# A change to a kernel

A Trainium2 kernel in raw Bass. Each change is traced through the code before it is run; then its result is given, and at the end why.

## The inputs

From the reference program:

~~~python
kernel_name = 'mk_metaformer_d2_conv_nchw256_r4_a02302'
~~~

The reference program's inputs, by name, type and shape:

~~~text
x: float32 [16, 64, 16, 16]
L0_conv_ca_w1: float32 [4, 64]
L0_conv_ca_b1: float32 [4]
L0_conv_ca_w2: float32 [64, 4]
L0_conv_ca_b2: float32 [64]
L0_conv_sa_w: float32 [1, 64, 3, 3]
L0_conv_sa_b: float32 [1]
L0_conv_tp_w1: float32 [4, 64]
L0_conv_tp_b1: float32 [4]
L0_conv_tp_w2: float32 [1, 4]
L0_conv_tp_b2: float32 [1]
L0_ffn_router_w: float32 [8, 64]
L0_ffn_w1: float32 [8, 64, 64]
L0_ffn_b1: float32 [8, 64]
L0_ffn_w2: float32 [8, 64, 64]
L0_ffn_b2: float32 [8, 64]
L1_conv_Wq: float32 [128, 64]
L1_conv_bq: float32 [128]
L1_conv_Wk: float32 [16, 64]
L1_conv_bk: float32 [16]
L1_conv_Wv: float32 [16, 64]
L1_conv_bv: float32 [16]
L1_conv_Wo: float32 [64, 128]
L1_conv_bo: float32 [64]
L1_ffn_Wr: float32 [64, 8]
L1_ffn_br: float32 [8]
L1_ffn_W1: float32 [8, 64, 64]
L1_ffn_b1: float32 [8, 64]
L1_ffn_g1: float32 [8, 64]
L1_ffn_be1: float32 [8, 64]
L1_ffn_m1: float32 [8, 64]
L1_ffn_v1: float32 [8, 64]
L1_ffn_W2: float32 [8, 64, 64]
L1_ffn_b2: float32 [8, 64]
L1_ffn_g2: float32 [8, 64]
L1_ffn_be2: float32 [8, 64]
L1_ffn_m2: float32 [8, 64]
L1_ffn_v2: float32 [8, 64]
L1_ffn_Wo: float32 [8, 64, 64]
L1_ffn_bo: float32 [8, 64]
~~~

## The kernel

This version passes the check below. Parts that the changes do not touch are left out, as marked.

~~~python
from contextlib import ExitStack
import numpy as np
import concourse.bass as bass
from concourse import mybir
F32 = mybir.dt.float32
F32R = mybir.dt.float32r
F16 = mybir.dt.float16
ALU = mybir.AluOpType
ACT = mybir.ActivationFunctionType
AX_X = mybir.AxisListType.X
P = 128
C = 64
B, H, W = 16, 16, 16
N = H * W
HALVES = 2
BH = B // HALVES
COLS = BH * N
Q = 512
NQ = COLS // Q
CR = 4
TAPS = 9
E = 8
PAIRS = E // 2
HEADS, KD = 8, 16
PITCH = W + 1
MAP = PITCH * (H + 1)
LEAD = PITCH + 1
FLAT = BH * MAP
VALUE_BITS = 23
STEP = 256.0
SCALE = STEP * 2 ** 20
TOP = STEP * 2 ** VALUE_BITS
QUANT = 0.85
POS = np.float32(QUANT) * np.float32(C * N - 1)
LOW = int(np.floor(POS))
W_HIGH = float(np.float32(POS - np.floor(POS)))
W_LOW = float(np.float32(1) - np.float32(W_HIGH))
RANK = C * N - LOW
GROUP = 8
ACT_COLS = 1024
DVE_COLS = COLS - ACT_COLS
# ... lines 42 to 54 left out
AT = {}
NCOL = 0
# ... lines 57 to 60 left out
EARLY = SPLIT0
def metaformer_kernel(nc, x_dram, weights_dram, out_dram):
    ctx = ExitStack()
    with ctx:
        def sb(name, shape, dt=F32):
            return ctx.enter_context(nc.sbuf_tensor(name, shape, dt))
        def sem(name):
            return ctx.enter_context(nc.semaphore(name))
        WT = sb("weights", [P, NCOL])
        def w(name, rows=slice(0, P), cols=None):
            a, b = AT[name]
            if cols is not None:
                a, b = a + cols.start, a + cols.stop
            return WT[rows, a:b]
        X = sb("x_resid", [P, COLS])
        HID = sb("hidden_of_all_tokens", [P, BH * COLS])
        QX, QT, SW, REL, AB, SQ, XC, RS = (HID[:, i * COLS:(i + 1) * COLS] for i in range(BH))
        T = sb("x_normed", [P, COLS])
        S = sb("x_split", [P, HALVES, COLS], F32R)
        ident_r = sb("ident_r", [P, P], F32R)
        PADDED = sb("taps_padded", [18, FLAT + 2 * LEAD])
        SHIFTED = sb("taps_shifted", [18, FLAT])
        TH = sb("threshold_hidden", [40, COLS])
        U = sb("gated_x", [P, COLS])
        pooled = sb("pooled", [P, BH])
        ca_h = sb("channel_hidden", [8, BH])
        CW = sb("channel_weights", [P, BH])
# ... lines 88 to 97 left out
        flag = sb("upper_is_next", [P, 1])
        gt = sb("quantile", [P, 1])
        gt8 = sb("quantile_spread", [P, BH])
        neg_gt = sb("neg_quantile", [P, BH])
        WH = sb("weights_high", [P, SPLIT1 - SPLIT0], F32R)
        WL = sb("weights_low", [P, SPLIT1 - SPLIT0], F32R)
        router2 = sb("router_parts", [P, 2 * E], F32R)
        f_wr2 = sb("f_router_parts", [P, 2 * E], F32R)
        def part(tile, name, rows=slice(0, P), cols=None):
            a, b = (n - SPLIT0 for n in AT[name])
            if cols is not None:
                a, b = a + cols.start, a + cols.stop
            return tile[rows, a:b]
        TILES = B * N // P
        logits = sb("logits", [P, TILES, E])
        best = sb("best_logit", [P, TILES])
        second = sb("second_logit", [P, TILES])
        is_best = sb("is_best", [P, TILES, E])
        is_second = sb("is_second", [P, TILES, E])
        key = sb("tie_key", [P, TILES, E])
        key_max = sb("tie_key_max", [P, TILES])
        lead = sb("share_lead", [P, TILES])
        share1 = sb("best_share", [P, TILES])
        share2 = sb("second_share", [P, TILES])
        combine = sb("combine", [P, TILES, E])
        combine2 = sb("combine_parts", [P, TILES, 2, E], F32R)
        CT = sb("combine_rows", [P, COLS], F32R)
        G, HS, H2 = (t[:, :].rearrange("p (g q) -> p g q", g=PAIRS) for t in (QT, U, QX))
        EKV = REL[0:4 * KD, :]
        EKVT = AB[:, 0:1024]
        MB = AB[:, 1024:2048].rearrange("p (h b c) -> p h b c", h=HALVES, b=BH)
        BD = H2.rearrange("p g (b n) -> p (g b) n", n=P)
        Q0 = G[:, 0:2]
        QB = HS
        QS = G[:, 2:4]
        kmax = sb("key_max", [32, BH])
        kbias = sb("key_bias", [32, BH])
        ksum = sb("key_sum", [32, BH])
        krec = sb("key_reciprocal", [32, BH])
        CTX = sb("contexts", [32, BH * 32])
        qmax = sb("query_max", [P, 2, 32])
        qsum = sb("query_sum", [P, 2, 32])
        qrec = sb("query_reciprocal", [P, 2, 32])
        bn_a = sb("bn_scale", [P, 2 * PAIRS])
        bn_c = sb("bn_shift", [P, 2 * PAIRS])
        f_logits = sb("f_logits", [P, 2, E])
        f_max = sb("f_max", [P, 2])
        f_sum = sb("f_sum", [P, 2])
        fT = sb("f_weights_rows", [E, N])
        FW = SW[:, 0:PAIRS * N].rearrange("p (g n) -> p g n", g=PAIRS)
        FB = SW[:, PAIRS * N:(PAIRS + 1) * N]
        H1 = G
        HW = HS
        PS = ctx.enter_context(nc.psum_tensor("ps", [P, 8, Q], F32))
        w_in, x_in, late_in = sem("weights_in"), sem("x_in"), sem("late_weights_in")
        xc_ready, xc_copied, sq_ready, var_ready = sem("xc_ready"), sem("xc_copied"), sem("sq_ready"), sem("var_ready")
        ln_taken, rs_ready, t_ready = sem("ln_taken"), sem("rs_ready"), sem("t_ready")
        abs_ready, q_in, rounded_ready = sem("abs_ready"), sem("quantile_in"), sem("rounded_ready")
        half_ready, bit_ready = sem("half_ready"), sem("bit_ready")
        step_ready, group_ready = sem("step_ready"), sem("group_ready")
        padded_zero, taps_ready, taps_out, th_out, shifted_in = sem("padded_zero"), sem("taps_ready"), sem("taps_out"), sem("th_out"), sem("shifted_in")
        rel_ready, rel_out, sw_ready, sw_out = sem("rel_ready"), sem("rel_out"), sem("sw_ready"), sem("sw_out")
        pooled_ready, ca1_ready, ca1_out, ca2_ready, cw_ready = sem("pooled_ready"), sem("ca1_ready"), sem("ca1_out"), sem("ca2_ready"), sem("cw_ready")
        u_ready, comp_ready = sem("u_ready"), sem("complement_ready")
        thr_ready, dve_counted, act_counted, counted = sem("thr_ready"), sem("dve_counted"), sem("act_counted"), sem("counted")
        chain_v, chain_a, chain_g = sem("vector_chain"), sem("scalar_chain"), sem("gpsimd_chain")
        top_ready, top_counted, above_ready, above_spread = sem("top_ready"), sem("top_counted"), sem("above_ready"), sem("above_spread")
        top_summed, gt_ready, gt_spread = sem("top_summed"), sem("gt_ready"), sem("gt_spread")
        split_high, split_low = sem("split_high"), sem("split_low")
        hi_ready, s_ready = sem("hi_ready"), sem("s_ready")
        logits_ready, top_v, lead_ready, tanh_ready, combine_ready = sem("logits_ready"), sem("top_chain"), sem("lead_ready"), sem("tanh_ready"), sem("combine_ready")
        ct_ready, ct_out, x_added = sem("ct_ready"), sem("ct_out"), sem("x_added")
        z_ready, gelu_done, cb_ready = ([sem(f"{n}{p}") for p in range(PAIRS)] for n in ("z_ready", "gelu_done", "cb_ready"))
        hs_ready, w2_done = ([sem(f"{n}{p}") for p in range(PAIRS)] for n in ("hs_ready", "w2_done"))
        y_taken, top_used = sem("y_taken"), sem("top_used")
        kv_ready, kmax_ready, kb_chain, ek_exp, ek_ready = (sem(n) for n in ("kv_ready", "kmax_ready", "kb_chain", "ek_exp", "ek_ready"))
        krec_ready, v_out, ekt_ready, ekt_out = (sem(n) for n in ("krec_ready", "v_out", "ekt_ready", "ekt_out"))
        q_ready, q_biased, qb_ready, qmax_ready, qsub_ready = (sem(n) for n in ("q_ready", "q_biased", "qb_ready", "qmax_ready", "qsub_ready"))
        qexp_ready, qsum_ready, qrec_ready, qn_ready, qs_ready = (sem(n) for n in ("qexp_ready", "qsum_ready", "qrec_ready", "qn_ready", "qs_ready"))
        cx_ready, cx_out, heads_ready, bd_ready, mb_ready, mb_out = (sem(n) for n in ("cx_ready", "cx_out", "heads_ready", "bd_ready", "mb_ready", "mb_out"))
        a_ready, x3_ready = sem("a_ready"), sem("x3_ready")
        bn_chain, bn_chain2, bn_rs, fl_ready, fl_chain, fe_ready, fw_ready = (sem(n) for n in ("bn_chain", "bn_chain2", "bn_rs", "fl_ready", "fl_chain", "fe_ready", "fw_ready"))
        ft_ready, ft_out, fb_ready, fb_out, bias_added = (sem(n) for n in ("ft_ready", "ft_out", "fb_ready", "fb_out", "bias_added"))
        z1_ready, h1_ready, z2_ready = ([sem(f"{n}{p}") for p in range(PAIRS)] for n in ("z1_ready", "h1_ready", "z2_ready"))
        h2_ready, hw_ready, wo_done = ([sem(f"{n}{p}") for p in range(PAIRS)] for n in ("h2_ready", "hw_ready", "wo_done"))
        x4_ready, rows_zero = sem("x4_ready"), sem("rows_zero")
        diff_ready, mask_ready, gated_ready, x1_ready = sem("diff_ready"), sem("mask_ready"), sem("gated_ready"), sem("x1_ready")
        out_done = sem("out_done")
        def cols(q, n=Q):
            return slice(q * n, (q + 1) * n)
        def maps(ap):
            return ap.rearrange("p (b y x) -> p b y x", b=2, y=H)
        def padded_maps(ap, q):
            return ap[:, 2 * q * MAP:2 * (q + 1) * MAP].rearrange("p (b y x) -> p b y x", b=2, x=PITCH)[:, :, 0:H, 0:W]
        class Chain:
            def __init__(self, eng, s):
                self.eng, self.s, self.n = eng, s, 0
            def __call__(self, ins):
                self.n += 1
                ins.then_inc(self.s, 1)
            def wait(self):
                self.eng.wait_ge(self.s, self.n)
        block = ctx.enter_context(nc.Block())
        def ln_pe_center(pe, n, q, x_wait):
            x_wait(q)
            if 4 * n + q >= 2:
                pe.wait_ge(xc_copied, 4 * n + q - 1)
            if n == 1:
                pe.matmul(PS[:, q % 2], w("center"), X[:, cols(q)], start=True, stop=False)
                pe.wait_ge(gated_ready, q + 1)
                pe.matmul(PS[:, q % 2], w("center"), U[:, cols(q)], start=False, stop=True).then_inc(xc_ready, 1)
            else:
                pe.matmul(PS[:, q % 2], w("center"), X[:, cols(q)], start=True, stop=True).then_inc(xc_ready, 1)
        def ln_pe_var(pe, n, q):
            pe.wait_ge(sq_ready, 4 * n + q + 1)
            if 4 * n + q >= 2:
                pe.wait_ge(ln_taken, 4 * n + q - 1)
            pe.matmul(PS[:, 2 + q % 2], w("mean"), SQ[:, cols(q)], start=True, stop=True).then_inc(var_ready, 1)
        def ln_pe(pe, n, x_wait):
            for q in range(NQ + 1):
                if q < NQ:
                    ln_pe_center(pe, n, q, x_wait)
                if q >= 1:
                    ln_pe_var(pe, n, q - 1)
        def ln_act_square(act, n, q):
            act.wait_ge(xc_copied, 4 * n + q + 1)
            act.activation(SQ[:, cols(q)], XC[:, cols(q)], ACT.Square).then_inc(sq_ready, 1)
        def ln_pool_square(pool, n, q):
            pool.wait_ge(xc_copied, 4 * n + q + 1)
            pool.tensor_tensor(SQ[:, cols(q)], XC[:, cols(q)], XC[:, cols(q)], ALU.mult).then_inc(sq_ready, 1)
        def ln_act_rstd(act, n, q, eps_col):
            act.wait_ge(var_ready, 4 * n + q + 1)
            if n:
                act.wait_ge(t_ready, 4 * n)
            act.activation(RS[:, cols(q)], PS[:, 2 + q % 2], ACT.Ln, bias=w("eps", cols=slice(eps_col, eps_col + 1))).then_inc(ln_taken, 1)
            act.wait_ge(ln_taken, 4 * n + q + 1)
            act.activation(RS[:, cols(q)], RS[:, cols(q)], ACT.Exp, scale=-0.5).then_inc(rs_ready, 1)
        def ln_act(act, n, eps_col):
            for q in range(NQ + 1):
                if q < NQ:
                    ln_act_square(act, n, q)
                if q >= 1:
                    ln_act_rstd(act, n, q - 1, eps_col)
        def ln_dve_copy(dve, n, q):
            dve.wait_ge(xc_ready, 4 * n + q + 1)
            if n:
                dve.wait_ge(t_ready, 4 * n)
            dve.tensor_copy(XC[:, cols(q)], PS[:, q % 2]).then_inc(xc_copied, 1)
        def ln_dve_scale(dve, n, q, t_free=None):
            dve.wait_ge(rs_ready, 4 * n + q + 1)
            dve.wait_ge(xc_copied, 4 * n + q + 1)
            if t_free:
                t_free(q)
            dve.tensor_tensor(T[:, cols(q)], XC[:, cols(q)], RS[:, cols(q)], ALU.mult).then_inc(t_ready, 1)
        def ln_dve(dve, n, t_free=None):
            for q in range(NQ + 2):
                if q < NQ:
                    ln_dve_copy(dve, n, q)
                if q >= 2:
                    ln_dve_scale(dve, n, q - 2, t_free)
        def split_act(act, n, q, s_free=None):
            act.wait_ge(t_ready, 4 * n + q + 1)
            if s_free:
                s_free()
            act.activation(S[0:C, 0, cols(q)], T[0:C, cols(q)], ACT.Copy).then_inc(hi_ready, 1)
            act.activation(S[C:P, 1, cols(q)], T[C:P, cols(q)], ACT.Copy).then_inc(hi_ready, 1)
        def split_dve(dve, n, q):
            for h, (own, other) in enumerate(((slice(0, C), slice(C, P)), (slice(C, P), slice(0, C)))):
                dve.wait_ge(hi_ready, 2 * NQ * (n // 2) + 2 * q + h + 1)
                dve.tensor_tensor(S[other, h, cols(q)], T[own, cols(q)], S[own, h, cols(q)].bitcast(F32),
                                  ALU.subtract).then_inc(s_ready, 1)
        def ln_split_act(act, n, eps_col, s_free=None):
            for q in range(NQ + 1):
                if q < NQ:
                    ln_act_rstd(act, n, q, eps_col)
                if q >= 1:
                    split_act(act, n, q - 1, s_free)
        def ln_split_dve(dve, n, t_free=None):
            for q in range(NQ + 3):
                if q < NQ:
                    ln_dve_copy(dve, n, q)
                if 2 <= q < NQ + 2:
                    ln_dve_scale(dve, n, q - 2, t_free)
                if q >= 3:
                    split_dve(dve, n, q - 3)
        def pair(name, p, tile=None, n=P):
            c = slice(p * n, (p + 1) * n)
            return w(name, cols=c) if tile is None else part(tile, name, cols=c)
        def two_pass(pe, out, name, p, rhs, start=True, stop=True):
            pe.matmul(out, pair(name, p, WH), rhs, start=start, stop=False)
            return pe.matmul(out, pair(name, p, WL), rhs, start=False, stop=stop)
        def after(eng, i):
            return i + 1 if isinstance(i, int) else eng.snap(i + 1)
        def it_values(eng, i):
            i = i if isinstance(i, int) else eng.snap(i)
            return i, after(eng, i)
        def wait_last(eng, s, n):
            if not (isinstance(n, int) and n == 0):
                eng.wait_ge(s, n)
        HIDDEN_BANK = (5, 6, 7, 0)
        AHEAD = 5
        SHARES_AT = 4
        @block.sync
        def _(sp):
            x_v = x_dram.rearrange("(h b) c y x -> h c b (y x)", h=HALVES)
            for h in range(HALVES):
                sp.dma_start(X[h * C:(h + 1) * C, :].rearrange("c (b n) -> c b n", b=BH), x_v[h]).then_inc(x_in, 16)
            sp.dma_start(WT[:, 0:EARLY], weights_dram[:, 0:EARLY]).then_inc(w_in, 16)
            sp.dma_start(WT[:, EARLY:NCOL], weights_dram[:, EARLY:NCOL]).then_inc(late_in, 16)
            sp.wait_ge(abs_ready, NQ)
            for h in range(HALVES):
                for b in range(BH):
                    g = h * C + b * GROUP
                    sp.dma_start(QT[g:g + GROUP, :].rearrange("j (c n) -> j c n", c=C // GROUP),
                                 AB[h * C:(h + 1) * C, b * N:(b + 1) * N]
                                 ).then_inc(q_in, 16)
            sp.wait_ge(taps_out, NQ)
            for dy in range(3):
                for dx in range(3):
                    tap = 3 * dy + dx
                    off = LEAD + (dy - 1) * PITCH + dx - 1
                    sp.dma_start(SHIFTED[tap:18:TAPS, :], PADDED[tap:18:TAPS, off:off + FLAT]).then_inc(shifted_in, 16)
            o_v = out_dram.rearrange("(h b) c y x -> h b c (y x)", h=HALVES)
            with sp.Fori(0, BH) as b0:
                b = sp.snap(b0)
                sp.wait_ge(x4_ready, b + 1)
                for h in range(HALVES):
                    sp.dma_start(o_v[h, bass.ds(b, 1)].rearrange("b c n -> (b c) n"), X[h * C:(h + 1) * C, bass.ds(b * N, N)]).then_inc(out_done, 16)
            sp.wait_ge(out_done, 16 * B)
        @block.tensor
        def _(pe):
            pe.wait_ge(w_in, 16)
            ln_pe(pe, 0, lambda q: pe.wait_ge(x_in, 32))
            for q in range(NQ):
                pe.wait_ge(t_ready, q + 1)
                if q >= 2:
                    pe.wait_ge(th_out, q - 1)
                    pe.wait_ge(taps_out, q - 1)
                pe.matmul(PS[0:40, 4 + q % 2], w("tap_th"), T[:, cols(q)], start=True, stop=True).then_inc(taps_ready, 1)
                pe.wait_ge(th_out, q + 1)
                if q >= 2:
                    pe.wait_ge(rel_out, q - 1)
                pe.matmul(PS[:, 6 + q % 2], w("tp_w2", slice(32, 40)), TH[32:40, cols(q)], start=True, stop=True).then_inc(rel_ready, 1)
            pe.wait_ge(pooled_ready, 1)
            pe.wait_ge(xc_copied, NQ)
            pe.matmul(PS[0:8, 0, 0:BH], w("ca_w1"), pooled[:, :], start=True, stop=True).then_inc(ca1_ready, 1)
            pe.wait_ge(ca1_out, 1)
            pe.matmul(PS[:, 1, 0:BH], w("ca_w2", slice(0, 8)), ca_h[:, :], start=True, stop=True).then_inc(ca2_ready, 1)
            for q in range(NQ):
                pe.wait_ge(shifted_in, 16 * TAPS)
                bank = 4 + q % 4
                if bank < 6:
                    pe.wait_ge(th_out, NQ)
                    pe.wait_ge(taps_out, NQ)
                else:
                    pe.wait_ge(rel_out, NQ)
                pe.matmul(maps(PS[:, bank]), w("tap_sum", slice(0, 18)), padded_maps(SHIFTED, q),
                          start=True, stop=True).then_inc(sw_ready, 1)
            def sum_counts(r):
                pe.wait_ge(dve_counted, r + 1)
                pe.wait_ge(act_counted, r + 1)
                pe.matmul(PS[:, 0, 0:2], group16[:, :], counts[:, :], start=True, stop=True).then_inc(counted, 1)
            pe.wait_ge(group_ready, 1)
            with pe.Fori(0, VALUE_BITS) as r:
                sum_counts(pe.snap(r))
            pe.wait_ge(above_ready, 1)
            pe.wait_ge(cw_ready, 1)
            pe.matmul(PS[:, 1, 0:8], w("group"), above8[:, :], start=True, stop=True).then_inc(above_spread, 1)
            pe.wait_ge(top_counted, 1)
            pe.wait_ge(thr_ready, VALUE_BITS + 1)
            pe.matmul(PS[:, 0, 0:2], group16[:, :], counts[:, :], start=True, stop=True).then_inc(top_summed, 1)
            pe.wait_ge(gt_ready, 1)
            pe.matmul(PS[:, 2, 0:BH], w("mean"), gt8[:, :], start=True, stop=True).then_inc(gt_spread, 1)
            pe.wait_ge(top_used, 1)
            ln_pe(pe, 1, lambda q: None)
            pe.wait_ge(split_low, 2)
            pe.wait_ge(sw_out, NQ)
            def route(q):
                pe.wait_ge(s_ready, 2 * q + 2)
                for j in range(4 * q, 4 * q + 4):
                    for h in range(HALVES):
                        t = 2 * j + h
                        last = pe.matmul(PS[:, 4, 16 * t:16 * t + 16], S[:, h, cols(j, P)], router2[:, :], start=True, stop=True)
                last.then_inc(logits_ready, 1)
            def moe_up(it, n1, p):
                wait_last(pe, gelu_done[p], it)
                two_pass(pe, PS[:, HIDDEN_BANK[p]], "w1", p, S[:, :, bass.ds(it * N, N)]).then_inc(z_ready[p], 1)
            def moe_share(it, n1, p):
                wait_last(pe, hs_ready[(p + 2) % PAIRS], it if p < 2 else n1)
                for h in range(HALVES):
                    last = pe.matmul(PS[:, 1 + p % 2, cols(h, N)], part(WH, "sel", cols=cols(h * PAIRS + p, P)),
                                     CT[:, bass.ds(it * N, N)], start=True, stop=True)
                last.then_inc(cb_ready[p], 1)
            def moe_down(it, n1, p):
                if p == 0:
                    wait_last(pe, y_taken, it)
                pe.wait_ge(hs_ready[p], n1)
                for h in range(HALVES):
                    last = pe.matmul(PS[h * C:(h + 1) * C, 3, 0:N], pair("w2", p, n=C), HS[:, p, cols(h, N)], start=p == 0, stop=p == PAIRS - 1)
                if p == 0:
                    pe.matmul(PS[:, 3, 0:N], part(WH, "b2"), CT[:, bass.ds(it * N, N)], start=False, stop=False)
                    last = pe.matmul(PS[:, 3, 0:N], part(WL, "b2"), CT[:, bass.ds(it * N, N)], start=False, stop=False)
                last.then_inc(w2_done[p], 1)
            def moe_mix(i, up=False, last=False):
                it, n1 = it_values(pe, i)
                n2 = None if last else after(pe, n1)
                ahead = [it + AHEAD, it + AHEAD + 1] if isinstance(it, int) else [pe.snap(it + AHEAD), pe.snap(it + AHEAD + 1)]
                for p in range(PAIRS):
                    if up:
                        moe_up(*ahead, p)
                    if p < 2:
                        moe_share(it, n1, p + 2)
                    elif not last:
                        moe_share(n1, n2, p - 2)
                    moe_down(it, n1, p)
            route(0)
            pe.wait_ge(xc_copied, 2 * NQ)
            for p in range(PAIRS):
                moe_up(0, 1, p)
            for q in range(1, NQ):
                route(q)
            with pe.Fori(1, AHEAD) as i:
                it, n1 = it_values(pe, i)
                for p in range(PAIRS):
                    moe_up(it, n1, p)
            pe.wait_ge(combine_ready, 2)
            pe.wait_ge(ln_taken, 2 * NQ)
            for q in range(NQ):
                for j in range(4 * q, 4 * q + 4):
                    last = pe.transpose(PS[0:32, 1 + q, cols(j % 4, P)], combine2[:, 2 * j:2 * j + 2].rearrange("p t s e -> p (t s e)").bitcast(F32), w("ident"))
                last.then_inc(ct_ready, 1)
            pe.wait_ge(ct_out, NQ)
            moe_share(0, 1, 0)
            moe_share(0, 1, 1)
            for it in range(BH - AHEAD):
                moe_mix(it, up=True)
            with pe.Fori(BH - AHEAD, BH - 1) as i:
                moe_mix(i)
            moe_mix(BH - 1, last=True)
            for p in range(PAIRS):
                pe.wait_ge(gelu_done[p], BH)
                pe.wait_ge(hs_ready[p], BH)
            ln_pe(pe, 2, lambda q: pe.wait_ge(y_taken, 2 * q + 2))
            for q in range(NQ):
                pe.wait_ge(t_ready, 2 * NQ + q + 1)
                if q >= 2:
                    pe.wait_ge(ek_exp, 2 * (q - 1))
                    pe.wait_ge(v_out, q - 1)
                pe.matmul(PS[0:4 * KD, 6 + q % 2], w("wkv"), T[:, cols(q)], start=True, stop=True).then_inc(kv_ready, 1)
            def queries(it):
                if it >= 2:
                    pe.wait_ge(q_biased, it - 1)
                for h in range(HALVES):
                    last = pe.matmul(PS[:, it % 2, cols(h, N)], w("wq", cols=cols(h, P)), T[:, cols(it, N)], start=True, stop=True)
                last.then_inc(q_ready, 1)
            pe.wait_ge(xc_copied, 3 * NQ)
            queries(0)
            queries(1)
            for g in range(2):
                pe.wait_ge(ek_ready, 2 * g + 2)
                pe.wait_ge(v_out, 2 * g + 2)
                for t in range(8):
                    last = pe.transpose(PS[:, 4 + g, cols(t, 4 * KD)], EKV[:, cols(8 * g + t, P)], w("ident", slice(0, 4 * KD), slice(0, 4 * KD)))
                last.then_inc(ekt_ready, 1)
            pe.wait_ge(ln_taken, 3 * NQ)
            for it in range(BH):
                if it % 4 == 0:
                    pe.wait_ge(ekt_out, it // 4 + 1)
                for jj in range(2):
                    tile = (2 * it + jj) * 4 * KD
                    last = pe.matmul(PS[0:32, 2, cols(it, 32)], EKVT[:, tile + 32:tile + 64], EKVT[:, tile:tile + 32], start=jj == 0, stop=jj == 1)
            last.then_inc(cx_ready, 1)
            pe.wait_ge(cx_out, 1)
            for h in range(HALVES):
                last = pe.matmul(PS[:, 3, cols(h, P)], w("to_heads", slice(0, 32), cols(h, P)),
                                 CTX[:, :].rearrange("p (b h d) -> p h b d", b=BH, h=HALVES)[:, h], start=True, stop=True)
            last.then_inc(heads_ready, 1)
            queries(2)
            for h in range(HALVES):
                pe.wait_ge(bd_ready, h + 1)
                for b in range(BH):
                    last = pe.matmul(PS[:, 4 + h, cols(b, C)], BD[:, h * BH + b], w("wo"), start=True, stop=True)
                last.then_inc(mb_ready, 1)
            queries(3)
            pe.wait_ge(mb_out, HALVES)
            pe.wait_ge(ek_exp, BH)
            for it in range(BH):
                pe.wait_ge(qs_ready, it + 1)
                if it >= 2:
                    pe.wait_ge(x3_ready, it - 1)
                for h in range(HALVES):
                    last = pe.matmul(PS[h * C:(h + 1) * C, 6 + it % 2, 0:N], MB[:, h, it], QS[:, it % 2, cols(h, N)], start=True, stop=True)
                last.then_inc(a_ready, 1)
                if it + 4 < BH:
                    queries(it + 4)
            ln_pe(pe, 3, lambda q: pe.wait_ge(x3_ready, 2 * q + 2))
            for jj in range(2):
                for b in range(BH):
                    pe.wait_ge(s_ready, 2 * NQ + 2 * (b // 2) + 2)
                    for h in range(HALVES):
                        last = pe.matmul(PS[:, 4, 16 * jj:16 * jj + 16], S[:, h, cols(2 * b + jj, P)], f_wr2[:, :],
                                         start=b == 0 and h == 0, stop=b == BH - 1 and h == 1)
            last.then_inc(fl_ready, 1)
            pe.wait_ge(fw_ready, 1)
            for jj in range(2):
                last = pe.transpose(PS[0:E, 5, cols(jj, P)], f_logits[:, jj], w("ident"))
            last.then_inc(ft_ready, 1)
            pe.wait_ge(ft_out, 1)
            for p in range(PAIRS):
                pe.matmul(PS[:, 6 + p // 2, cols(p % 2, N)], w("sel", slice(0, E), cols(p, P)), fT[:, :], start=True, stop=True).then_inc(fb_ready, 1)
            pe.wait_ge(fl_chain, 1)
            pe.matmul(PS[:, 4, 0:N], w("f_bo", slice(0, E)), fT[:, :], start=True, stop=True).then_inc(fb_ready, 1)
            def f_up(it, n1, p):
                wait_last(pe, h1_ready[(p + 2) % PAIRS], it if p < 2 else n1)
                two_pass(pe, PS[:, p % 2], "f_w1", p, S[:, :, bass.ds(it * N, N)]).then_inc(z1_ready[p], 1)
            def f_mid(it, n1, p):
                pe.wait_ge(h1_ready[p], n1)
                wait_last(pe, h2_ready[(p + 2) % PAIRS], it if p < 2 else n1)
                pe.matmul(PS[:, 2 + p % 2], pair("f_w2", p), H1[:, p], start=True, stop=True).then_inc(z2_ready[p], 1)
            def f_down(it, n1, p):
                if p == 0:
                    wait_last(pe, x4_ready, it)
                pe.wait_ge(hw_ready[p], n1)
                for h in range(HALVES):
                    last = pe.matmul(PS[h * C:(h + 1) * C, 4, 0:N], pair("f_wo", p, n=C), HW[:, p, cols(h, N)], start=p == 0, stop=p == PAIRS - 1)
                last.then_inc(wo_done[p], 1)
            def f_body(i, last=False):
                it, n1 = it_values(pe, i)
                n2 = None if last else after(pe, n1)
                f_up(it, n1, 2)
                f_mid(it, n1, 1)
                f_down(it, n1, 0)
                f_up(it, n1, 3)
                f_mid(it, n1, 2)
                f_down(it, n1, 1)
                if not last:
                    f_up(n1, n2, 0)
                f_mid(it, n1, 3)
                f_down(it, n1, 2)
                if not last:
                    f_up(n1, n2, 1)
                    f_mid(n1, n2, 0)
                f_down(it, n1, 3)
            pe.wait_ge(ln_taken, 4 * NQ)
            pe.wait_ge(xc_copied, 4 * NQ)
            pe.wait_ge(fb_out, PAIRS + 1)
            f_up(0, 1, 0)
            f_up(0, 1, 1)
            f_mid(0, 1, 0)
            f_body(0)
            with pe.Fori(1, BH - 1) as i:
                f_body(i)
            f_body(BH - 1, last=True)
        @block.scalar
        def _(act):
            act.preload_act_table_set("natural_log_exp_and_others")
            act.wait_ge(w_in, 16)
            ln_act(act, 0, 0)
            for q in range(NQ):
                act.wait_ge(t_ready, q + 1)
                act.activation(AB[:, cols(q)], T[:, cols(q)], ACT.Abs, scale=SCALE).then_inc(abs_ready, 1)
            act.wait_ge(padded_zero, 1)
            for q in range(NQ):
                act.wait_ge(taps_ready, q + 1)
                act.activation(TH[32:40, cols(q)], PS[32:40, 4 + q % 2], ACT.Relu, bias=w("tp_b1", slice(32, 40))).then_inc(th_out, 1)
                act.activation(padded_maps(PADDED[:, LEAD:LEAD + FLAT], q), maps(PS[0:18, 4 + q % 2]), ACT.Copy).then_inc(taps_out, 1)
                act.wait_ge(rel_ready, q + 1)
                act.activation(REL[:, cols(q)], PS[:, 6 + q % 2], ACT.Sigmoid, bias=w("tp_b2")).then_inc(rel_out, 1)
            act.wait_ge(ca1_ready, 1)
            act.activation(ca_h[:, :], PS[0:8, 0, 0:BH], ACT.Relu, bias=w("ca_b1", slice(0, 8)), scale=1.0 / N).then_inc(ca1_out, 1)
            act.wait_ge(ca2_ready, 1)
            act.activation(CW[:, :], PS[:, 1, 0:BH], ACT.Sigmoid, bias=w("ca_b2")).then_inc(cw_ready, 1)
            for q in range(NQ):
                act.wait_ge(sw_ready, q + 1)
                act.activation(SW[:, cols(q)], PS[:, 4 + q % 4], ACT.Sigmoid, bias=w("sa_b")).then_inc(sw_out, 1)
            act.wait_ge(rounded_ready, 1)
            act.wait_ge(var_ready, NQ)
            with act.Fori(0, VALUE_BITS) as r0:
                r = act.snap(r0)
                act.wait_ge(thr_ready, r + 1)
                with nc.allow_low_precision(reason="whole numbers up to 2048"):
                    act.activation(SQ[:, 0:ACT_COLS], QT[:, DVE_COLS:COLS], ACT.Sigmoid, bias=thr[:, 0:1], scale=-1.0,
                                   accum_out=counts[:, 1:2]).then_inc(act_counted, 1)
            act.wait_ge(top_ready, 1)
            with nc.allow_low_precision(reason="whole numbers up to 2048"):
                act.activation(SQ[:, :], QT[:, :], ACT.Sigmoid, bias=thr_top[:, 0:1], scale=-1.0,
                               accum_out=counts[:, 1:2]).then_inc(top_counted, 1)
            for q in range(NQ):
                act.wait_ge(diff_ready, 2 * q + 2)
                act.activation(AB[:, cols(q)], AB[:, cols(q)], ACT.Sigmoid, scale=10.0 / SCALE).then_inc(mask_ready, 1)
            act.preload_act_table_set("natural_log_exp_and_others")
            act.wait_ge(top_counted, 1)
            ln_split_act(act, 1, 1)
            act.preload_act_table(ACT.Gelu)
            def moe_gelu(i):
                it, n1 = it_values(act, i)
                for p in range(PAIRS):
                    act.wait_ge(z_ready[p], n1)
                    act.activation(HID[:, bass.ds(it * COLS + p * Q, Q)], PS[:, HIDDEN_BANK[p]], ACT.Gelu, bias=w("b1", cols=slice(p, p + 1))).then_inc(gelu_done[p], 1)
            with act.Fori(0, SHARES_AT) as i:
                moe_gelu(i)
            act.wait_ge(lead_ready, 1)
            act.activation(lead[:, :], lead[:, :], ACT.Tanh, scale=0.5).then_inc(tanh_ready, 1)
            with act.Fori(SHARES_AT, BH) as i:
                moe_gelu(i)
            act.preload_act_table_set("natural_log_exp_and_others")
            for q in range(NQ + 3):
                if q < NQ:
                    ln_act_square(act, 2, q)
                if 1 <= q <= NQ:
                    ln_act_rstd(act, 2, q - 1, 0)
                if q >= 3:
                    r = q - 3
                    act.wait_ge(kv_ready, r + 1)
                    act.activation(EKV[32:64, cols(r)], PS[32:64, 6 + r % 2], ACT.Identity, bias=w("kv_bias", slice(32, 64))).then_inc(v_out, 1)
                    act.wait_ge(kb_chain, 2 * r + 2)
                    for b in (2 * r, 2 * r + 1):
                        act.activation(EKV[0:32, cols(b, N)], PS[0:32, 6 + r % 2, cols(b % 2, N)], ACT.Exp, bias=kbias[:, b:b + 1],
                                       accum_out=ksum[:, b:b + 1]).then_inc(ek_exp, 1)
            def queries_out(it):
                act.wait_ge(q_ready, it + 1)
                if it >= 2:
                    act.wait_ge(qb_ready, it - 1)
                act.activation(Q0[:, it % 2], PS[:, it % 2], ACT.Identity, bias=w("bq")).then_inc(q_biased, 1)
            def queries_exp(it):
                act.wait_ge(qsub_ready, it + 1)
                act.activation(QB[:, it % 4], QB[:, it % 4], ACT.Exp).then_inc(qexp_ready, 1)
            queries_out(0)
            queries_out(1)
            for g in range(2):
                act.wait_ge(ekt_ready, g + 1)
                act.activation(EKVT[:, cols(g)], PS[:, 4 + g], ACT.Copy).then_inc(ekt_out, 1)
            queries_exp(0)
            act.wait_ge(cx_ready, 1)
            act.activation(CTX[:, :], PS[0:32, 2, 0:N], ACT.Copy).then_inc(cx_out, 1)
            queries_out(2)
            queries_exp(1)
# ... lines 635 to 658 left out
            def bn_relu(out, bank, p, layer):
                n = layer * PAIRS + p
                return act.activation(out, PS[:, bank + p % 2], ACT.Relu, bias=bn_c[:, n:n + 1], scale=bn_a[:, n:n + 1])
            def f_h1(it, n1, p):
                act.wait_ge(z1_ready[p], n1)
                wait_last(act, z2_ready[p], it)
                bn_relu(H1[:, p], 0, p, 0).then_inc(h1_ready[p], 1)
            def f_h2(it, n1, p):
                act.wait_ge(z2_ready[p], n1)
                wait_last(act, hw_ready[p], it)
                bn_relu(H2[:, p], 2, p, 1).then_inc(h2_ready[p], 1)
# ... lines 670 to 692 left out
        def _(dve):
# ... lines 694 to 706 left out
            def count_below(n):
                dve.wait_ge(thr_ready, n)
                with nc.allow_low_precision(reason="whole numbers up to 2048"):
                    dve.tensor_scalar(XC[:, 0:DVE_COLS], QT[:, 0:DVE_COLS], thr[:, 0:1], None, ALU.is_lt, ALU.add,
                                      accum_out=counts[:, 0:1]).then_inc(dve_counted, 1)
                dve.tensor_scalar(step[:, :], step[:, :], 0.5, None, ALU.mult).then_inc(step_ready, 1)
                dve.wait_ge(step_ready, n)
                dve.scalar_tensor_tensor(thr_half[:, :], step[:, :], -0.5, thr[:, :], ALU.mult, ALU.add).then_inc(half_ready, 1)
            def set_bit(n):
                dve.wait_ge(counted, n)
                dve.tensor_scalar(bit[:, :], PS[:, 0, 0:1], PS[:, 0, 1:2], C * N - RANK + 0.5, ALU.add, ALU.is_lt).then_inc(bit_ready, 1)
                dve.wait_ge(bit_ready, n)
                dve.wait_ge(half_ready, n)
                dve.scalar_tensor_tensor(thr[:, :], bit[:, :], step[:, 0:1], thr_half[:, :], ALU.mult, ALU.add).then_inc(thr_ready, 1)
# ... lines 721 to 765 left out
            def by_token(ap, n=E):
                return ap[:, :].unsqueeze(2).to_broadcast([P, TILES, n])
# ... lines 768 to 798 left out
            for q in range(NQ):
                dve.wait_ge(ct_ready, q + 1)
                dve.tensor_copy(CT[0:32, cols(q)], PS[0:32, 1 + q]).then_inc(ct_out, 1)
            def moe_scale(it, n1, p):
                dve.wait_ge(gelu_done[p], n1)
                dve.wait_ge(cb_ready[p], n1)
                wait_last(dve, w2_done[p], it)
                dve.tensor_tensor(HS[:, p], HID[:, bass.ds(it * COLS + p * Q, Q)], PS[:, 1 + p % 2], ALU.mult).then_inc(hs_ready[p], 1)
            def moe_add(it, n1):
                dve.wait_ge(w2_done[PAIRS - 1], n1)
                x_it = X[:, bass.ds(it * N, N)]
                dve.tensor_tensor(x_it, PS[:, 3, 0:N], x_it, ALU.add).then_inc(y_taken, 1)
# ... lines 811 to 841 left out
            def by_head(ap):
                return ap.rearrange("p (g d) -> p g d", d=KD)
            def queries_max(it):
                dve.wait_ge(q_biased, it + 1)
                if it >= 4:
                    dve.wait_ge(qs_ready, it - 3)
                dve.transpose(QB[:, it % 4], Q0[:, it % 2]).then_inc(qb_ready, 1)
                dve.wait_ge(qb_ready, it + 1)
                if it >= 2:
                    dve.wait_ge(qsub_ready, it - 1)
                dve.reduce_max(qmax[:, it % 2], by_head(QB[:, it % 4]), AX_X).then_inc(qmax_ready, 1)
            def queries_sum(it):
                dve.wait_ge(qexp_ready, it + 1)
                dve.tensor_reduce(qsum[:, it % 2], by_head(QB[:, it % 4]), AX_X, ALU.add).then_inc(qsum_ready, 1)
                dve.wait_ge(qsum_ready, it + 1)
                if it >= 2:
                    dve.wait_ge(qn_ready, it - 1)
                dve.reciprocal(qrec[:, it % 2], qsum[:, it % 2]).then_inc(qrec_ready, 1)
            def queries_back(it):
                dve.wait_ge(qn_ready, it + 1)
                if it >= 2:
                    dve.wait_ge(a_ready, it - 1)
                dve.transpose(QS[:, it % 2], QB[:, it % 4]).then_inc(qs_ready, 1)
            def attn_add(it):
                dve.wait_ge(a_ready, it + 1)
                dve.scalar_tensor_tensor(X[:, cols(it, N)], PS[:, 6 + it % 2, 0:N], w("bo"), X[:, cols(it, N)], ALU.add, ALU.add).then_inc(x3_ready, 1)
# ... lines 868 to 909 left out
            def f_scale(it, n1, p):
                dve.wait_ge(h2_ready[p], n1)
                wait_last(dve, wo_done[p], it)
                dve.tensor_tensor(HW[:, p].rearrange("p (h n) -> p h n", h=HALVES), H2[:, p].rearrange("p (h n) -> p h n", h=HALVES),
                                  FW[:, p].unsqueeze(1).to_broadcast([P, HALVES, N]), ALU.mult).then_inc(hw_ready[p], 1)
            def f_add(it, n1):
                dve.wait_ge(wo_done[PAIRS - 1], n1)
                x_it = X[:, bass.ds(it * N, N)]
                dve.tensor_tensor(x_it, PS[:, 4, 0:N], x_it, ALU.add).then_inc(x4_ready, 1)
# ... lines 919 to 933 left out
        def _(pool):
            pool.memset(PADDED[:, :], 0.0).then_inc(padded_zero, 1)
            pool.memset(CT[:, :].bitcast(F32), 0.0).then_inc(rows_zero, 1)
            pool.wait_ge(rounded_ready, 1)
            pool.tensor_scalar(QX[:, :], QT[:, :], -1.0, TOP, ALU.mult, ALU.add).then_inc(comp_ready, 1)
            pool.wait_ge(late_in, 16)
            pool.tensor_copy(WH[:, :], WT[:, SPLIT0:SPLIT1]).then_inc(split_high, 1)
            pool.wait_ge(split_high, 1)
            pool.tensor_tensor(WL[:, :], WT[:, SPLIT0:SPLIT1], WH[:, :].bitcast(F32), ALU.subtract).then_inc(split_low, 1)
            pool.wait_ge(split_low, 1)
            for both, name in ((router2, "router"), (f_wr2, "f_wr")):
                pool.tensor_copy(both[:, 0:E], part(WH, name))
                last = pool.tensor_copy(both[:, E:2 * E], part(WL, name))
            last.then_inc(split_low, 1)
            pool.wait_ge(cw_ready, 1)
            pool.wait_ge(t_ready, NQ)
            pool.wait_ge(sw_out, NQ)
            for q in range(NQ):
                pool.tensor_tensor(U[:, cols(q)].rearrange("p (b n) -> p b n", n=N), T[:, cols(q)].rearrange("p (b n) -> p b n", n=N),
                                   CW[:, 2 * q:2 * q + 2].unsqueeze(2).to_broadcast([P, 2, N]), ALU.mult).then_inc(chain_g, 1)
                pool.wait_ge(chain_g, q + 1)
                pool.tensor_tensor(U[:, cols(q)], U[:, cols(q)], SW[:, cols(q)], ALU.mult).then_inc(u_ready, 1)
            for q in range(NQ):
                ln_pool_square(pool, 1, q)
            for q in range(NQ):
                pool.tensor_tensor(X[:, cols(q)], X[:, cols(q)], U[:, cols(q)], ALU.add).then_inc(x1_ready, 1)
            for q in range(NQ):
                pool.wait_ge(t_ready, NQ + q + 1)
                pool.wait_ge(x1_ready, q + 1)
                pool.tensor_tensor(X[:, cols(q)], X[:, cols(q)], T[:, cols(q)], ALU.add).then_inc(x_added, 1)
            for s in range(BH + 1):
                if s < BH:
                    pool.wait_ge(qmax_ready, s + 1)
                    q3 = QB[:, s % 4].rearrange("p (g d) -> p g d", d=KD)
                    pool.tensor_tensor(q3, q3, qmax[:, s % 2].unsqueeze(2).to_broadcast([P, 32, KD]), ALU.subtract).then_inc(qsub_ready, 1)
                if s >= 1:
                    pool.wait_ge(qrec_ready, s)
                    q3 = QB[:, (s - 1) % 4].rearrange("p (g d) -> p g d", d=KD)
                    pool.tensor_tensor(q3, q3, qrec[:, (s - 1) % 2].unsqueeze(2).to_broadcast([P, 32, KD]), ALU.mult).then_inc(qn_ready, 1)
            for q in range(NQ):
                ln_pool_square(pool, 3, q)
            pool.wait_ge(fb_out, PAIRS + 1)
            for q in range(NQ):
                pool.wait_ge(xc_ready, 3 * NQ + q + 1)
                pool.wait_ge(x3_ready, BH)
                x_q = X[:, cols(q)].rearrange("p (b n) -> p b n", n=N)
                pool.tensor_tensor(x_q, x_q, FB[:, :].unsqueeze(1).to_broadcast([P, 2, N]), ALU.add).then_inc(bias_added, 1)
def pack_weights(v):
    a = np.zeros((P, NCOL), np.float32)
    def put(name, rows, value, cols=slice(None)):
        lo, hi = AT[name]
        a[rows, lo:hi][:, cols] = value
# ... lines 986 to 991 left out
    put("mask8", slice(None), np.tile(np.eye(8), (P // 8, 1)))
    put("gt_sel", slice(None), np.tile(np.kron(np.eye(BH), np.full((GROUP, 1), 8.0)), (HALVES, 1)))
    for h, rows in enumerate(half):
# ... lines 995 to 1019 left out
        put("to_heads", slice(h * KD, (h + 1) * KD), np.tile(np.eye(KD), (1, HEADS)), slice(h * P, (h + 1) * P))
        put("bo", rows, v["L1_conv_bo"][:, None])
        put("f_bo", slice(0, E), v["L1_ffn_bo"], slice(h * C, (h + 1) * C))
    def pairs(x):
        return x.reshape(PAIRS, P).T
# ... lines 1025 to 1042 left out
def kernel(**inputs):
    import concourse.bacc as bacc
    from concourse.bass_utils import run_bass_kernel_spmd
    v = {k: np.asarray(a) for k, a in inputs.items()}
    arrays = {"in_x": np.ascontiguousarray(v["x"]), "in_weights": pack_weights(v)}
    nc = bacc.Bacc("TRN2", target_bir_lowering=False, num_devices=1)
    aps = [nc.dram_tensor(n, a.shape, F32, kind="ExternalInput").ap() for n, a in arrays.items()]
    out = nc.dram_tensor("out_x", v["x"].shape, F32, kind="ExternalOutput").ap()
    metaformer_kernel(nc, *aps, out)
    return run_bass_kernel_spmd(nc, [arrays], core_ids=[0]).results[0]["out_x"]
~~~

## The check

Each version is built for the chip and then run in the instruction-level simulator with its race detector on. The run must end, and the outputs must be finite and agree with the reference within bounds. A version can fail by a data race, a semaphore race, a deadlock, NaN or inf, wrong values, a read of memory that it has not written, or a refusal by the build. The simulator fills memory that was never written with NaN and refuses most reads of bytes that still belong to an earlier tile.

## Change 1, to the kernel above

~~~diff
--- before.py
+++ after.py
@@ -295,8 +295,8 @@
             if not (isinstance(n, int) and n == 0):
                 eng.wait_ge(s, n)
         HIDDEN_BANK = (5, 6, 7, 0)
-        AHEAD = 5
-        SHARES_AT = 4
+        AHEAD = 7
+        SHARES_AT = 3
         @block.sync
         def _(sp):
             x_v = x_dram.rearrange("(h b) c y x -> h c b (y x)", h=HALVES)
@@ -383,6 +383,8 @@
                 wait_last(pe, gelu_done[p], it)
                 two_pass(pe, PS[:, HIDDEN_BANK[p]], "w1", p, S[:, :, bass.ds(it * N, N)]).then_inc(z_ready[p], 1)
             def moe_share(it, n1, p):
+                if isinstance(it, int) and it % 2 == 0 and p == 0 and it // 2 < NQ:
+                    pe.wait_ge(ct_out, it // 2 + 1)
                 wait_last(pe, hs_ready[(p + 2) % PAIRS], it if p < 2 else n1)
                 for h in range(HALVES):
                     last = pe.matmul(PS[:, 1 + p % 2, cols(h, N)], part(WH, "sel", cols=cols(h * PAIRS + p, P)),
@@ -426,11 +428,12 @@
                 for j in range(4 * q, 4 * q + 4):
                     last = pe.transpose(PS[0:32, 1 + q, cols(j % 4, P)], combine2[:, 2 * j:2 * j + 2].rearrange("p t s e -> p (t s e)").bitcast(F32), w("ident"))
                 last.then_inc(ct_ready, 1)
-            pe.wait_ge(ct_out, NQ)
+            pe.wait_ge(ct_out, 1)
             moe_share(0, 1, 0)
             moe_share(0, 1, 1)
             for it in range(BH - AHEAD):
                 moe_mix(it, up=True)
+            pe.wait_ge(ct_out, NQ)
             with pe.Fori(BH - AHEAD, BH - 1) as i:
                 moe_mix(i)
             moe_mix(BH - 1, last=True)
~~~

### Trace

1. The diff, hunk by hunk.
 - Constants: `AHEAD` goes 5 to 7 and `SHARES_AT` 4 to 3. This touches the trips of `moe_up`, `moe_mix` and `moe_gelu`, the HID slots and banks 5, 6, 7, 0.
 - `moe_share` gains a wait on `ct_out` for Python-int even `it` with p 0. It touches CT and banks 1 and 2.
 - After the transposes, `pe.wait_ge(ct_out, NQ)` becomes `pe.wait_ge(ct_out, 1)`.
 - `pe.wait_ge(ct_out, NQ)` now stands before the Fori of `moe_mix`.

2. Trips with `AHEAD` 7. Trip 0 of `moe_up` runs first, then `pe.Fori(1, AHEAD)` runs 1 to 6. `range(BH - AHEAD)` is only it = 0, whose `ahead` is [7, 8], so `moe_up(7, 8, p)` runs. All eight are issued once. The Fori covers mixes 1 to 6, and `moe_mix(BH - 1, last=True)` covers 7. No trip is lost or doubled.

3. Can the deeper prefetch deadlock with the scalar engine? `moe_up(6)` waits `gelu_done[p]` at 6, meaning gelus 0 to 5. The scalar queue runs 0 to 2, then stops at `act.wait_ge(lead_ready, 1)`. The logits come from `route(0)` to `route(3)`, all issued before the Fori, so the tensor queue need not pass `moe_up(3)` for the logits to exist. `combine_ready` needs tanh, which now sits after gelu 2. The vector lines producing `lead_ready` are left out; the printed lines show no cycle.

4. Do earlier gelus overwrite live HID slots? Gelus 5 and 6 can now precede the shares, writing SQ and XC. Norm 1 reads XC in `ln_dve_scale`; T then passes through `hi_ready` and `s_ready`, and `pe.wait_ge(s_ready, 2 * q + 2)` for q = 3 precedes `moe_up(1)`. SQ is consumed by `ln_pe_var` before the routes. RS in slot 7 is read by the same scale. These slots close.

5. Are the CT columns present when read? The copies are `dve.tensor_copy(CT[0:32, cols(q)], PS[0:32, 1 + q]).then_inc(ct_out, 1)`, 512 columns each.
 - Shares for it = 0 read columns 0 to 255, inside copy 0.
 - Mix 0 issues `moe_share(1, 2, 0)`. The guard `it % 2 == 0` skips it = 1, but columns 256 to 511 are also in copy 0.
 - Share 2 is first issued inside mix 1, after the moved wait at 4.
 - `b2` in mix 0 reads columns 0 to 255.
 CT as an SBUF operand is therefore complete at every read.

6. The removed wait also protected PSUM. The transposes write `PS[0:32, 1 + q, ...]`, so q = 0, 1, 2, 3 use banks 1, 2, 3, 4. The vector engine reads bank 1 for copy 0, bank 2 for copy 1, bank 3 for copy 2 and bank 4 for copy 3. The shares write `PS[:, 1 + p % 2, cols(h, N)]`: bank 1 for even p, bank 2 for odd p. Which copy does each first share wait for?

7. `moe_share(0, 1, 0)` writes bank 1, with `ct_out` at 1 behind it. Copy 0 is complete, so bank 1 closes.

8. `moe_share(0, 1, 1)` writes bank 2, columns 0 to 511, all 128 partitions. Its waits are:
 - the new guard needs p == 0, so it adds none;
 - `wait_last(pe, hs_ready[(p + 2) % PAIRS], it if p < 2 else n1)` has n = 0, an int, so nothing is waited on.
 The last wait seen by the tensor queue is `ct_out` >= 1. Copy 1 reads bank 2, partitions 0 to 31, and signals only by `ct_out` reaching 2. It waits `ct_ready` 2, set by the transposes, which does not order it against a later matmul. Nothing orders this start=True write after the read.

9. Could something transitive order it? The first wait proving the vector queue beyond copy 1 is on `hs_ready[0]`, produced by `moe_scale` after all four copies. It is in `moe_share(0, 1, 2)` and `moe_down(0, 1, 0)`, both issued after the bank 2 write. The Trainium skill's PSUM page makes a tensor write beside a vector read in one bank and quadrant a collision, giving the reader wrong data.

10. Bank 3: `moe_down(0, 1, 0)` waits `hs_ready[0]` at 1, which follows copies 0 to 3 on the vector queue, a strict FIFO. Bank 4 is not written by the expert loop. Both close, as do later bank 2 shares, which wait `hs_ready[1]` or `hs_ready[3]` at 1 or more.

11. Ranking. The one fault found is the unordered pair on bank 2: the copy of `PS[0:32, 2]` into CT and the matmul of `moe_share(0, 1, 1)`. The missing ordering exists on every schedule. Wrong CT columns 512 to 1023 would be a consequence, but the race detector should meet the pair first. The forecast is a data race in PSUM bank 2.

Verdict before the run: it fails with a data race (chance of passing: 4 in 100).

### Result

The version failed with a data race.

~~~text
PsumBankConflict: PSUM bank conflict (core 0): PE WRITE(ps) and the earlier DVE READ(ps) both use PSUM bank 2, partitions 0-31, and nothing orders them: the earlier instruction is DVE instruction #192 and engine PE is only synchronized with DVE instructions through #191.
Prior Instruction I-1434 : DVE TensorCopy wait:S[ct_ready]>=2 out=[dt.float32r@combine_rows_set+512:[[2048, 32], [1, 512]]] in=[dt.float32@ps_set+1024:[[4096, 32], [1, 512]]]  update:S[ct_out]++1
Current Instruction I-324 :  PE Matmult out=[dt.float32@ps_set+1024:[[4096, 128], [1, 256]]] in=[dt.float32r@combine_rows_set:[[2048, 128], [1, 256]], dt.float32r@weights_high_set+272:[[2320, 128], [1, 128]]] start_tensor_calc=True stop_tensor_calc=True tile_size=(128, 128) tile_position=(0, 0) 
~~~

## Trying a fix

Step 8 of the trace found this fault. The message's DVE TensorCopy at `combine_rows_set+512`, reading `ps_set+1024`, is copy 1; the PE Matmult is `moe_share(0, 1, 1)`. Synchronization through #191 covers copy 0, while #192 needs `ct_out` at 2.

~~~diff
--- before.py
+++ after.py
@@ -431,4 +431,5 @@
             pe.wait_ge(ct_out, 1)
             moe_share(0, 1, 0)
+            pe.wait_ge(ct_out, 2)
             moe_share(0, 1, 1)
             for it in range(BH - AHEAD):
~~~

The wait at 2 puts the bank 2 write after copy 1, while `moe_share(0, 1, 0)` still needs only copy 0. All the transposes are already issued, so the wait adds no cycle. Bank 3 and later shares wait on `hs_ready`, behind all copies. The remaining risk is left-out vector code touching the HID slots that gelus 5 and 6 can now write earlier, a fault the first run could have hidden. Chance of passing: 88 in 100.

The patched version passed the check.

The pass confirms that `pe.wait_ge(ct_out, 2)` cures the bank 2 fault: it orders copy 1 before `moe_share(0, 1, 1)`. It holds that share, and the tensor instructions queued behind it, until copy 1 is done; the first share still needs copy 0 alone, and `AHEAD = 7` and `SHARES_AT = 3` stay. The risk named for gelus 5 and 6 did not show in the check, though no run tested those constants alone, and the patched version was not run on a chip.

## Why change 1 failed

The deciding rule, from the PSUM page of the Trainium skill, is that accesses by two engines to one bank and quadrant must be ordered. In the starting kernel `pe.wait_ge(ct_out, NQ)` protected the source banks of the copies as well as CT.

By that page a chip would be harmed whenever the two overlap: `PSUM_COLLISION` and mostly wrong data for the reader. The share also overwrites the very columns that copy 1 reads, so a share that landed before the copy began would give it wrong values without any collision. Neither case was run on a chip.

The trace in hindsight. The trace's forecast was right, by the right cause. Steps 8 and 9 decided it and hold: no wait covers the bank 2 write, and the first later ordering stands behind it.

Step 3 leaned on left-out vector lines for `lead_ready`. The patched version keeps `SHARES_AT = 3` and `AHEAD = 7` and passes, so the deeper prefetch argued in steps 3 and 4 has now been run past the fault, with no deadlock and no race on the HID slots. The pass also agrees with step 10's closing of banks 3 and 4.

To carry over. When a wait on a PSUM-to-SBUF copy count is lowered, check the source banks as well as the destination columns: each matmul that overwrites a source bank must be ordered after the copy out of that bank, by the copy count or by another wait such as `hs_ready`, even if its operands need only the first copy.
